# A change to a kernel

A Trainium2 kernel in raw Bass. Each change is traced through the code before it is run; then its result is given, and at the end why.

## The inputs

From the reference program:

~~~python
kernel_name = 'mk_seq_preln_d1_jaxref_r4_c6da50'
_drawn_inputs = setup_inputs
def setup_inputs(seed: int=0):
    np.random.seed(seed)
    _w = jnp.asarray
    def _L0_attn_setup():
        import jax, jax.numpy as jnp
        import numpy as np
        B, T, D = (4, 1024, 256)
        HD = 64
        H = D // HD
        C = 64
        key = jax.random.key(seed)
        k1, k2, k3 = jax.random.split(key, 3)
        out = jax.random.normal(k1, (B, T, D), jnp.float32)
        W_write = jax.random.normal(k2, (D, D), jnp.float32) * 0.03
        W_read = jax.random.normal(k3, (D, D), jnp.float32) * 0.03
        decay = jnp.full((H,), 4.6, jnp.float32)
        log_alpha = jnp.log(jnp.full((H,), 0.03, jnp.float32))
        return {'out': out, 'W_write': W_write, 'W_read': W_read, 'decay': decay, 'log_alpha': log_alpha}
    _L0_attn_in = _L0_attn_setup()
    def _L0_ffn_setup():
        import jax, jax.numpy as jnp
        import numpy as np
        NUM_EXPERTS = 8
        TOP_K = 2
        key = jax.random.key(seed)
        ks = jax.random.split(key, 6)
        B, S, D, F = (2, 512, 256, 1024)
        E = NUM_EXPERTS
        sd = 1.0 / np.sqrt(D)
        sf = 1.0 / np.sqrt(F)
        return {'x': jax.random.normal(ks[0], (B, S, D), dtype=jnp.float32), 'gate_w': jax.random.normal(ks[1], (E, D), dtype=jnp.float32) * sd, 'w1': jax.random.uniform(ks[2], (F, E, D), dtype=jnp.float32, minval=-sd, maxval=sd), 'b1': jax.random.uniform(ks[3], (E, F), dtype=jnp.float32, minval=-sd, maxval=sd), 'w2': jax.random.uniform(ks[4], (D, E, F), dtype=jnp.float32, minval=-sf, maxval=sf), 'b2': jax.random.uniform(ks[5], (E, D), dtype=jnp.float32, minval=-sf, maxval=sf)}
    _L0_ffn_in = _L0_ffn_setup()
    _d = {'L0_attn_out': _L0_attn_in['out'], 'L0_attn_W_write': _L0_attn_in['W_write'], 'L0_attn_W_read': _L0_attn_in['W_read'], 'L0_attn_decay': _L0_attn_in['decay'], 'L0_attn_log_alpha': _L0_attn_in['log_alpha'], 'L0_ffn_gate_w': _L0_ffn_in['gate_w'], 'L0_ffn_w1': _L0_ffn_in['w1'], 'L0_ffn_b1': _L0_ffn_in['b1'], 'L0_ffn_w2': _L0_ffn_in['w2'], 'L0_ffn_b2': _L0_ffn_in['b2']}
    _x0 = _d['L0_attn_out']
    _d['L0_attn_out'] = jax.random.normal(jax.random.fold_in(jax.random.key(seed), 1), (2, 2048, 256), dtype=_x0.dtype)
    del _x0
    return _d
def setup_inputs(seed=0):
    import zlib
    import numpy as np
    out = dict(_drawn_inputs(seed))
    spreads = {'L0_attn_decay': (4.599999904632568, 0.2), 'L0_attn_log_alpha': (-3.5065579414367676, 0.2)}
    factors = {'L0_ffn_b1': 8.0, 'L0_ffn_b2': 8.0}
    for name, (base, spread) in spreads.items():
        noise = np.random.default_rng([zlib.crc32(name.encode()), seed]).standard_normal(out[name].shape)
        drawn = base * np.exp(spread * noise) if base else spread * noise
        out[name] = jnp.asarray(drawn.astype(out[name].dtype))
    for name, factor in factors.items():
        out[name] = (out[name] * factor).astype(out[name].dtype)
    return out
~~~

## The kernel

This version passes the check below. Parts that the changes do not touch are left out, as marked.

~~~python
from contextlib import ExitStack
import numpy as np
import concourse.bass as bass
from concourse import mybir
F32 = mybir.dt.float32
F16 = mybir.dt.float16
BF16 = mybir.dt.bfloat16
I32 = mybir.dt.int32
U32 = mybir.dt.uint32
ALU = mybir.AluOpType
ACT = mybir.ActivationFunctionType
AX = mybir.AxisListType
P = 128
B, T, D = 2, 2048, 256
H, HD = 4, 64
E, F = 8, 1024
KD = D // P
MF = F // P
NCH = T // P
TOK = B * T
EPS = 1e-5
TILE = 256
CAP = TOK + TILE
NT = (2 * TOK + E * (TILE - 1)) // TILE
ROW = D + E + 1
WSCALE = 64.0
PIECE = 1024
NPIECE = E * 4
EW = 4 * 2 * PIECE
LAG = 5
PEEL1 = LAG + 2
CONST = {}
# ... lines 33 to 38 left out
NCONST = _at
# ... lines 40 to 60 left out
def build(nc, x, w_write, w_read, decay, log_alpha, gate_w, experts, b1, b2, const, out):
    with ExitStack() as ctx:
        def sb(name, shape, dt=F32):
            return ctx.enter_context(nc.sbuf_tensor(name, shape, dt))
        def sem(name):
            return ctx.enter_context(nc.semaphore(name))
        sent = nc.dram_tensor("sent_rows", (E * CAP + TILE, ROW), F32, kind="Internal").ap()
        x_rows = x.rearrange("b t d -> (b t) d")
        weights = sb("weights", [P, E * EW], F16)
        consts = sb("consts", [P, NCONST])
        def const_of(name, rows=P):
            a, w = CONST[name]
            return consts[0:rows, a:a + w]
        ident = const_of("ident")
        before = const_of("before")
# ... lines 76 to 88 left out
        decayC = sb("decayC", [P, KD])
# ... lines 90 to 100 left out
        tile_exp_i = tab_i[:, E + NT:E + 2 * NT]
        ARENA = 16128
        arena = sb("arena", [P, ARENA])
        at = [0]
        def carve(words):
            a = at[0]
            at[0] += words
            assert at[0] <= ARENA, at[0]
            return arena[:, a:a + words]
# ... lines 110 to 119 left out
        xmT = carve(2 * D).rearrange("p (b k t) -> p b k t", b=2, k=KD)
        row = carve(2 * 2 * ROW).rearrange("p (s b w) -> p s b w", s=2, b=2)
        state = carve(2 * D).rearrange("p (b k i) -> p b k i", b=2, k=KD)
        faded = carve(2 * D).rearrange("p (b k i) -> p b k i", b=2, k=KD)
        staged = carve(2 * PIECE).rearrange("p (b w) -> p b w", b=2)
        end_one = at[0]
        at[0] = 0
        wcur = carve(EW).bitcast(F16).rearrange("p (s w) -> p s w", s=2)
        b2_all = carve(E * D)
        tile_in = carve(2 * 2 * ROW).rearrange("p (s c w) -> p s c w", s=2, c=2)
        tileT = carve(2 * 4 * TILE // 2).bitcast(F16).rearrange("p (s k t) -> p s k t", s=2, k=4)
        act = carve(2 * 2 * TILE).rearrange("p (s w) -> p s w", s=2)
        h_hi = carve(2 * TILE).bitcast(F16).rearrange("p (s m t) -> p s m t", s=2, m=2)
        h_lo = carve(2 * TILE).bitcast(F16).rearrange("p (s m t) -> p s m t", s=2, m=2)
        yout = carve(2 * 2 * D).rearrange("p (s c d) -> p s c d", s=2, c=2)
        b1_cur = carve(2 * MF).rearrange("p (s m) -> p s m", s=2)
        b2_cur = carve(2 * D).rearrange("p (s d) -> p s d", s=2)
        gate_cur = carve(4).rearrange("p (s c) -> p s c", s=2)
        tok_cur = carve(4).bitcast(I32).rearrange("p (s c) -> p s c", s=2)
# ... lines 139 to 166 left out
        psum = ctx.enter_context(nc.psum_tensor("psum", [P, 8, 512], F32))
# ... lines 168 to 175 left out
        ps_state = psum[:, 6, :].rearrange("p (b k i) -> p b k i", b=2, k=KD)
# ... lines 177 to 185 left out
        w_in = sem("w_in")
# ... lines 187 to 189 left out
        S = {n: sem(n) for n in (
            "stats1_done", "moments1_done", "ve1_done", "rs1_done", "xn_done", "xT_ps", "xT_done", "xcol_done",
            "res_done", "keys_done", "queries_done", "val_ps", "val_done", "score_ps", "score_done",
            "read_ps", "read_done", "readcol_done", "state_ps", "state_done", "faded_done", "proj_ps",
            "x1_done", "stats2_done", "moments2_done", "ve2_done", "rs2_done", "xm_done", "hi_done", "lo_done",
            "mT_ps", "mT_done", "logit_ps", "logit_done", "top_done", "top_at_done", "shifted_done", "exp_done",
            "pick_done", "mask_done", "esum_done", "rsum_done", "masked_done", "rank_ps", "slots_done",
            "picked_done", "slot_i_done", "base_done", "gates_done", "token_done", "whi_done", "wlo_done")}
        carrier = [sem("carrier_dve"), sem("carrier_pool")]
        table_done = sem("table_done")
        table_step = sem("table_step")
        pad_out = sem("pad_out")
        b2_in = sem("b2_in")
        tile_ld = [sem(f"tile_ld{s}") for s in range(2)]
        S2 = {n: sem(n) for n in ("tileT_ps", "tileT_done", "prep_done", "wcur_done", "h_ps", "act_done",
                                  "hhi_done", "split_done", "l2_done", "ybias_done", "yout_done")}
        added = sem("added")
        block = ctx.enter_context(nc.Block())
        def is_int(n):
            return isinstance(n, int)
        def active(n, lag):
            return not is_int(n) or 0 <= n - lag < NCH
        def reached(eng, name, n):
            if not is_int(n) or n >= 0:
                eng.wait_ge(S[name], n + 1)
        def plainly(eng, *waits):
            for s, v in waits:
                if not is_int(v) or v > 0:
                    eng.wait_ge(s, v)
            if any(not is_int(v) for s, v in waits):
                eng.sem_inc(carrier[eng is nc.gpsimd], 1)
        def loaded(eng, slot_sem, n, par, each=16):
            if not is_int(n) or n >= 0:
                eng.wait_ge(slot_sem, (n - par) * (each // 2) + each)
        def stage_one(eng, step):
            for n in range(PEEL1):
                step(n, n % 2)
            trips = (NCH - 1 - PEEL1) // 2
            with eng.Fori(0, trips) as j:
                step(2 * j + PEEL1, PEEL1 % 2)
                step(2 * j + PEEL1 + 1, (PEEL1 + 1) % 2)
            for n in range(PEEL1 + 2 * trips, NCH + LAG + 1):
                step(n, n % 2)
        def stored(eng):
            for s in range(2):
                eng.wait_ge(x1_out[s], 16 * NCH // 2)
            eng.wait_ge(zrow_out, 16)
# ... lines 237 to 243 left out
        def stage_two(eng, step):
            step(-1, 1)
            step(0, 0)
            step(1, 1)
            trips = (NT - 4) // 2
            with eng.Fori(0, trips) as j:
                step(2 * j + 2, 0)
                step(2 * j + 3, 1)
            for i in range(2 + 2 * trips, NT + 1):
                step(i, i % 2)
        def has(i):
            return not is_int(i) or 0 <= i < NT
        def came(eng, name, i, per=1, k=None):
            if not is_int(i) or i >= 0:
                eng.wait_ge(S2[name], i * per + (per if k is None else k + 1))
        @block.sync
        def _(sp):
# ... lines 261 to 273 left out
            def load_x(n, par):
                reached(sp, "res_done", n - 2)
                reached(sp, "xn_done", n - 2)
                sp.dma_start(xt[:, par], both(x_rows, n)).then_inc(x_in[par], 16)
            load_x(0, 0)
            def step(n, par):
                if active(n + 1, 0):
                    load_x(n + 1, 1 - par)
                if active(n, 0):
                    reached(sp, "whi_done", n - 1)
                    reached(sp, "wlo_done", n - 1)
                    src = experts[2 * n:2 * n + 2] if is_int(n) else experts[bass.ds(2 * n, 2)]
                    sp.dma_start(staged, src.rearrange("a p w -> p a w")).then_inc(w_in, 16)
                if active(n, 3):
                    m = n - 3
                    reached(sp, "x1_done", m)
                    if active(n, 1):
                        reached(sp, "res_done", m + 2)
                    sp.dma_start(both(out, m), res_of(m)).then_inc(x1_out[1 - par], 16)
# ... lines 293 to 299 left out
            for s in range(2):
                sp.wait_ge(row_out[s], 64 * NCH // 2)
            reached(sp, "gates_done", NCH - 1)
            stored(sp)
            sp.dma_start(b2_all, b2.rearrange("(a e) d -> a (e d)", a=1).to_broadcast([P, E * D])).then_inc(b2_in, 16)
            for e in range(E):
                r = sp.value_load(pad_row_i[0:1, e:e + 1], min_val=0, max_val=E * CAP - TILE)
                sp.dma_start(sent[bass.ds(r, TILE), :].rearrange("(p c) w -> p (c w)", c=2),
                             pad[:].rearrange("p c w -> p (c w)")).then_inc(pad_out, 16)
            sp.wait_ge(pad_out, 16 * (E + 1))
            def load_tile(i, par):
                came(sp, "tileT_ps", i - 2)
                came(sp, "prep_done", i - 2)
                at_i = tile_row_i[0:1, i:i + 1] if is_int(i) else tile_row_i[0:1, bass.ds(i, 1)]
                r = sp.value_load(at_i, min_val=0, max_val=E * CAP)
                sp.dma_start(tile_in[:, par].rearrange("p c w -> p (c w)"),
                             sent[bass.ds(r, TILE), :].rearrange("(p c) w -> p (c w)", c=2)).then_inc(tile_ld[par], 16)
            def step2(i, par):
                if has(i + 2):
                    load_tile(i + 2, par)
            load_tile(0, 0)
            stage_two(sp, step2)
        @block.gpsimd
        def _(pool):
# ... lines 324 to 329 left out
            def step(n, par):
# ... lines 331 to 340 left out
                for lag, moments, ve, rs, got, mid, end, used in (
                        (0, moments1, ve1, rs1, "moments1_done", "ve1_done", "rs1_done", "xn_done"),
                        (3, moments2, ve2, rs2, "moments2_done", "ve2_done", "rs2_done", "xm_done")):
                    if active(n, lag):
                        m = n - lag
                        plainly(pool, (S[got], m + 1))
                        pool.tensor_scalar(ve, moments[:, :, 1], EPS, None, ALU.add).then_inc(S[mid], 1)
                        reached(pool, mid, m)
                        reached(pool, used, m - 1)
                        pool.tensor_tensor(rs, ve, minus_half[:].to_broadcast([P, B]), ALU.pow).then_inc(S[end], 1)
                if active(n, 2):
                    m = n - 2
                    reached(pool, "state_done", m - 1)
                    for b in range(B):
                        last = pool.tensor_tensor(faded[:, b], state[:, b],
                                                  decayC[:].unsqueeze(2).to_broadcast([P, KD, P]), ALU.mult)
                    last.then_inc(S["faded_done"], 1)
                if active(n, 0):
                    reached(pool, "xn_done", n)
                    loaded(pool, x_in[par], n, par)
                    loaded(pool, x1_out[par], n - 4, par)
                    pool.tensor_tensor(res_of(n), xt[:, par], xn[:, par], ALU.add).then_inc(S["res_done"], 1)
                if active(n, 1):
                    m = n - 1
# ... lines 365 to 382 left out
                    pool.tensor_copy(row[:, mp, :, ROW - 1].bitcast(I32), src).then_inc(S["token_done"], 1)
# ... lines 384 to 391 left out
            stage_one(pool, step)
            stored(pool)
            def step2(i, par):
                if has(i - 1):
                    for c in range(2):
                        plainly(pool, (S2["yout_done"], (i - 1) * 2 + c + 1), (added, (i - 1) * 32 + c * 16))
                        pool.indirect_dma_start(
                            out=out, out_offset=bass.IndirectOffsetOnAxis(ap=tok_cur[:, 1 - par, c:c + 1], axis=0),
                            in_=yout[:, 1 - par, c], in_offset=None, compute_op=ALU.add).then_inc(added, 16)
            stage_two(pool, step2)
            pool.wait_ge(added, 32 * NT)
        @block.scalar
        def _(a):
            a.wait_ge(const_in, 16 * 11)
            a.activation(gam[:], rates[:], ACT.Exp, scale=-1.0).then_inc(setup_act, 1)
            a.wait_ge(setup_dve, 2)
            a.activation(lng[:], gam[:], ACT.Ln).then_inc(setup_act, 1)
# ... lines 409 to 413 left out
            for k in range(KD):
                a.activation(decayQ[:, k, :], const_of("index"), ACT.Exp, scale=lng[:, H + k:H + k + 1],
                             bias=alphas[:, H + k:H + k + 1]).then_inc(setup_act, 1)
            a.activation(decayC[:], lng[:, H:H + KD], ACT.Exp, scale=float(P)).then_inc(setup_act, 1)
            a.activation(ident16[:], ident, ACT.Copy).then_inc(setup_act, 1)
            a.activation(before16[:], before, ACT.Copy).then_inc(setup_act, 1)
            def split_high(n, half):
                if half == 0:
                    a.wait_ge(w_in, 16 * n + 16)
                o = (2 * n + half) * (2 * PIECE)
                dst = weights[:, o:o + PIECE] if is_int(o) else weights[:, bass.ds(o, PIECE)]
                ins = a.activation(dst, staged[:, half], ACT.Copy, scale=WSCALE)
                if half:
                    ins.then_inc(S["whi_done"], 1)
            def step(n, par):
                if active(n, 1):
                    m = n - 1
                    reached(a, "xT_ps", m)
                    reached(a, "score_ps", m - 2)
                    reached(a, "val_ps", m - 2)
                    reached(a, "queries_done", m - 2)
                    a.activation(xnT[:, 1 - par, :, :, 0:P].rearrange("p b k t -> p (b k) t"),
                                 ps_xT.rearrange("p b k t -> p (b k) t"), ACT.Copy).then_inc(S["xT_done"], 1)
                if (active(n, 1) and n - 1 != 0) if is_int(n) else True:
                    a.activation(xnT[:, par, :, :, P:P + 1].rearrange("p b k t -> p (b k) t"),
                                 ps_xT[:, :, :, 0:1].rearrange("p b k t -> p (b k) t"),
                                 ACT.Copy).then_inc(S["xcol_done"], 1)
                if is_int(n) and n - 1 == NCH:
                    a.activation(xnT[:, par, :, :, P:P + 1].rearrange("p b k t -> p (b k) t"),
                                 zcol[:], ACT.Copy).then_inc(S["xcol_done"], 1)
                if active(n, 4):
                    m = n - 4
                    reached(a, "mT_ps", m)
                    reached(a, "logit_ps", m - 1)
                    a.activation(xmT.rearrange("p b k t -> p (b k t)"), ps_mT.rearrange("p b k t -> p (b k t)"),
                                 ACT.Copy).then_inc(S["mT_done"], 1)
                if active(n, 5):
                    m = n - 5
                    reached(a, "shifted_done", m)
                    a.activation(shifted, shifted, ACT.Exp).then_inc(S["exp_done"], 1)
                if active(n, 0):
                    split_high(n, 0)
                if active(n, 2):
                    m = n - 2
                    reached(a, "val_ps", m)
                    reached(a, "state_ps", m - 1)
                    reached(a, "read_ps", m - 1)
                    a.activation(vals, ps_val, ACT.Copy).then_inc(S["val_done"], 1)
                if active(n, 4):
                    m = n - 4
                    reached(a, "xm_done", m)
                    loaded(a, row_out[par], m - 2, par, 64)
                    a.activation(row[:, par, :, 0:D].bitcast(F16)[:, :, 0:D], xm[:, par],
                                 ACT.Copy).then_inc(S["hi_done"], 1)
                if active(n, 0):
                    split_high(n, 1)
                if active(n, 2):
                    m = n - 2
                    reached(a, "read_ps", m)
                    reached(a, "proj_ps", m - 1)
                    a.activation(readsT[:, par, :, :, 1:P + 1].rearrange("p b k t -> p (b k) t"),
                                 ps_read.rearrange("p b k t -> p (b k) t"), ACT.Copy).then_inc(S["read_done"], 1)
                    a.activation(readsT[:, 1 - par, :, :, 0:1].rearrange("p b k t -> p (b k) t"),
                                 ps_read[:, :, :, P - 1:P].rearrange("p b k t -> p (b k) t"),
                                 ACT.Copy).then_inc(S["readcol_done"], 1)
            stage_one(a, step)
            a.wait_ge(table_done, 1)
            def gelu(i, par, pair):
                s = pair % 2
                came(a, "h_ps", i, 4, pair)
                if pair == 0:
                    came(a, "prep_done", i)
                if pair >= 2:
                    came(a, "split_done", i, 4, pair - 2)
                else:
                    came(a, "split_done", i - 1, 4, pair + 2)
                for m in range(2):
                    mm = 2 * pair + m
                    last = a.activation(act[:, s, m * TILE:(m + 1) * TILE], ps_h[:, s, m], ACT.Gelu_apprx_tanh,
                                        scale=1.0 / WSCALE, bias=b1_cur[:, par, mm:mm + 1])
                last.then_inc(S2["act_done"], 1)
            def step2(i, par):
                if has(i):
                    gelu(i, par, 0)
                if has(i - 1):
                    for c in range(2):
                        came(a, "ybias_done", i - 1, 2, c)
                        a.activation(yout[:, 1 - par, c], yout[:, 1 - par, c], ACT.Copy,
                                     scale=gate_cur[:, 1 - par, c:c + 1]).then_inc(S2["yout_done"], 1)
                if has(i):
                    gelu(i, par, 1)
                if has(i + 1):
                    came(a, "tileT_ps", i + 1)
                    came(a, "h_ps", i - 1, 4, 3)
                    a.activation(tileT[:, 1 - par].rearrange("p k t -> p (k t)"),
                                 ps_tileT.rearrange("p k t -> p (k t)"), ACT.Copy).then_inc(S2["tileT_done"], 1)
                if has(i):
                    gelu(i, par, 2)
                    gelu(i, par, 3)
            stage_two(a, step2)
        @block.vector
        def _(v):
# ... lines 516 to 528 left out
            for side in range(2):
                for k in range(KD):
                    v.tensor_tensor(decayM[:, side, k, :], decayM[:, side, k, :], before, ALU.mult).then_inc(setup_dve, 1)
            v.wait_ge(setup_dve, 12)
            def split_low(n, half):
                if half == 0:
                    reached(v, "whi_done", n)
                    v.wait_ge(w_in, 16 * n + 16)
                o = (2 * n + half) * (2 * PIECE)
                hi = weights[:, o:o + PIECE] if is_int(o) else weights[:, bass.ds(o, PIECE)]
                lo = weights[:, o + PIECE:o + 2 * PIECE] if is_int(o) else weights[:, bass.ds(o + PIECE, PIECE)]
                ins = v.scalar_tensor_tensor(out=lo, in0=staged[:, half], scalar=WSCALE, in1=hi, op0=ALU.mult,
                                             op1=ALU.subtract)
                if half:
                    ins.then_inc(S["wlo_done"], 1)
            def step(n, par):
                if active(n, 5):
                    m = n - 5
# ... lines 547 to 608 left out
                        last = v.tensor_tensor(scores[:, b].rearrange("p s k t -> p s (k t)"), ps_score[:, :, b],
                                               decayM[:].rearrange("p s k t -> p s (k t)"), ALU.mult)
                    last.then_inc(S["score_done"], 1)
                if active(n, 0):
                    split_low(n, 0)
                if active(n, 3):
                    m = n - 3
                    reached(v, "rs2_done", m)
# ... lines 617 to 622 left out
                if active(n, 5):
# ... lines 624 to 635 left out
                    v.tensor_tensor(base[:], ps_total, base[:], ALU.add).then_inc(S["base_done"], 1)
# ... lines 637 to 645 left out
                    with nc.allow_low_precision(reason="whole numbers below 2**24"):
                        v.tensor_reduce(slot_i, picked[:].rearrange("p b k e -> p (b k) e"), AX.X,
                                        ALU.add).then_inc(S["slot_i_done"], 1)
                if active(n, 2):
                    m = n - 2
                    reached(v, "state_ps", m)
                    reached(v, "faded_done", m)
                    reached(v, "read_ps", m)
                    for side in range(2):
                        d = slice(side * HD, (side + 1) * HD)
                        last = v.tensor_tensor(state[d, :, :, d].rearrange("p b k i -> p (b k) i"),
                                               ps_state[d, :, :, d].rearrange("p b k i -> p (b k) i"),
                                               faded[d, :, :, d].rearrange("p b k i -> p (b k) i"), ALU.add)
                    last.then_inc(S["state_done"], 1)
                if active(n, 4):
                    m = n - 4
                    reached(v, "logit_ps", m)
                    reached(v, "top_at_done", m - 1)
                    v.tensor_copy(logit, ps_logit).then_inc(S["logit_done"], 1)
                if active(n, 0):
                    split_low(n, 1)
            stage_one(v, step)
            count = [0]
            def link(ins):
                count[0] += 1
                ins.then_inc(table_step, 1)
                v.wait_ge(table_step, count[0])
            cnt, tiles, ends = (tab[:, i * E:(i + 1) * E] for i in range(3))
            t_exp, t_end, t_off, t_row, t_cl, t_tmp = (tab[:, 3 * E + i * NT:3 * E + (i + 1) * NT] for i in range(6))
            J = TOK // TILE
# ... lines 676 to 701 left out
            for s in range(2):
                v.wait_ge(row_out[s], 64 * NCH // 2)
            reached(v, "logit_ps", NCH - 1)
            v.memset(gate_cur[:], 0.0).then_inc(table_done, 1)
            v.wait_ge(table_done, 1)
            def split(i, pair):
                s = pair % 2
                came(v, "act_done", i, 4, pair)
                if pair >= 2:
                    came(v, "l2_done", i, 4, pair - 2)
                else:
                    came(v, "l2_done", i - 1, 4, pair + 2)
                hi = h_hi[:, s].rearrange("p m t -> p (m t)")
                v.tensor_copy(hi, act[:, s]).then_inc(S2["hhi_done"], 1)
                came(v, "hhi_done", i, 4, pair)
                v.tensor_tensor(h_lo[:, s].rearrange("p m t -> p (m t)"), act[:, s], hi,
                                ALU.subtract).then_inc(S2["split_done"], 1)
            def step2(i, par):
                if has(i + 1):
                    at_i = tile_exp_i[0:1, i + 1:i + 2] if is_int(i) else tile_exp_i[0:1, bass.ds(i + 1, 1)]
                    e = v.value_load(at_i, min_val=0, max_val=E - 1)
                def fetch(part):
                    w = 2 * PIECE
                    v.tensor_copy(wcur[:, 1 - par, part * w:(part + 1) * w],
                                  weights[:, bass.ds(e * EW + part * w, w)]).then_inc(S2["wcur_done"], 1)
                if has(i):
                    split(i, 0)
                if has(i - 1):
                    for c in range(2):
                        came(v, "l2_done", i - 1, 4)
                        if is_int(i) and i == 1:
                            v.wait_ge(b2_in, 16)
                        if not is_int(i) or i >= 3:
                            v.wait_ge(added, (i - 2) * 32)
                        v.scalar_tensor_tensor(out=yout[:, 1 - par, c], in0=ps_y[:, 1 - par, c], scalar=1.0 / WSCALE,
                                               in1=b2_cur[:, 1 - par], op0=ALU.mult,
                                               op1=ALU.add).then_inc(S2["ybias_done"], 1)
                for part in range(4):
                    if has(i + 1):
                        if part == 0:
                            came(v, "l2_done", i - 1, 4)
                        fetch(part)
                    if has(i) and part < 3:
                        split(i, part + 1)
                if has(i + 1):
                    v.wait_ge(tile_ld[1 - par], ((i + 1) - (1 - par)) * 8 + 16)
                    if is_int(i) and i == -1:
                        v.wait_ge(b2_in, 16)
                    came(v, "yout_done", i - 1, 2)
                    came(v, "ybias_done", i - 1, 2)
                    if not is_int(i) or i >= 1:
                        v.wait_ge(added, i * 32)
                    v.tensor_copy(b1_cur[:, 1 - par], b1T[:].rearrange("p e m -> p (e m)")[:, bass.ds(e * MF, MF)])
                    v.tensor_copy(b2_cur[:, 1 - par], b2_all[:, bass.ds(e * D, D)])
                    for c in range(2):
                        v.tensor_copy(gate_cur[:, 1 - par, c:c + 1], tile_in[:, 1 - par, c, bass.ds(e + D, 1)])
                    v.tensor_copy(tok_cur[:, 1 - par], tile_in[:, 1 - par, :, ROW - 1].bitcast(I32)).then_inc(
                        S2["prep_done"], 1)
            stage_two(v, step2)
        @block.tensor
        def _(pe):
# ... lines 763 to 860 left out
            def first(i, par, pair):
                s = pair % 2
                if pair == 0:
                    came(pe, "wcur_done", i, 4)
                    came(pe, "tileT_done", i)
                if pair >= 2:
                    came(pe, "act_done", i, 4, pair - 2)
                else:
                    came(pe, "act_done", i - 1, 4, pair + 2)
                for mm in range(2):
                    m = 2 * pair + mm
                    n = 0
                    for k in range(KD):
                        for lo, part in ((0, k), (0, KD + k), (1, k)):
                            last = pe.matmul(ps_h[:, s, mm], w1_of(par, k, lo, m), tileT[:, par, part],
                                             start=(n == 0), stop=(n == 3 * KD - 1))
                            n += 1
                last.then_inc(S2["h_ps"], 1)
            def second(i, par, pair):
                s = pair % 2
                came(pe, "split_done", i, 4, pair)
                if pair == 0:
                    came(pe, "ybias_done", i - 2, 2)
                for mm in range(2):
                    m = 2 * pair + mm
                    for c in range(2):
                        hh = h_hi[:, s, mm, c * P:(c + 1) * P]
                        hl = h_lo[:, s, mm, c * P:(c + 1) * P]
                        for n, (lhs, lo) in enumerate(((hh, 0), (hh, 1), (hl, 0))):
                            last = pe.matmul(ps_y[:, par, c], lhs, w2_of(par, m, lo), start=(m == 0 and n == 0),
                                             stop=(m == MF - 1 and n == 2))
                last.then_inc(S2["l2_done"], 1)
            def step2(i, par):
                if has(i):
                    first(i, par, 0)
                if has(i - 1):
                    second(i - 1, 1 - par, 3)
                if has(i):
                    first(i, par, 1)
                if has(i + 1):
                    pe.wait_ge(tile_ld[1 - par], ((i + 1) - (1 - par)) * 8 + 16)
                    came(pe, "tileT_done", i)
                    for part in range(4):
                        for c in range(2):
                            words = tile_in[:, 1 - par, c, 0:D].bitcast(F16)
                            last = pe.transpose(ps_tileT[:, part, c * P:(c + 1) * P],
                                                words[:, part * P:(part + 1) * P], ident16[:])
                    last.then_inc(S2["tileT_ps"], 1)
                if has(i):
                    second(i, par, 0)
                    first(i, par, 2)
                    second(i, par, 1)
                    first(i, par, 3)
                    second(i, par, 2)
            stage_two(pe, step2)
def kernel(L0_attn_out, L0_attn_W_write, L0_attn_W_read, L0_attn_decay, L0_attn_log_alpha,
           L0_ffn_gate_w, L0_ffn_w1, L0_ffn_b1, L0_ffn_w2, L0_ffn_b2):
# ... lines 918 to 936 left out
    args = [nc.dram_tensor(f"in_{n}", v.shape, mybir.dt.from_np(v.dtype), kind="ExternalInput").ap()
            for n, v in arrays.items()]
    out = nc.dram_tensor("out", (TOK + TILE, D), F32, kind="ExternalOutput").ap()
# ... lines 940 to 943 left out
~~~

## The check

Each version is built for the chip and then run in the instruction-level simulator with its race detector on. The run must end, and the outputs must be finite and agree with the reference within bounds. A version can fail by a data race, a semaphore race, a deadlock, NaN or inf, wrong values, a read of memory that it has not written, or a refusal by the build. The simulator fills memory that was never written with NaN and refuses most reads of bytes that still belong to an earlier tile.

## Change 1, to the kernel above

~~~diff
--- before.py
+++ after.py
@@ -26,7 +26,7 @@
 WSCALE = 64.0
 PIECE = 1024
 NPIECE = E * 4
-EW = 4 * 2 * PIECE
+EW = 4 * PIECE
 LAG = 5
 PEEL1 = LAG + 2
 CONST = {}
@@ -66,7 +66,7 @@
             return ctx.enter_context(nc.semaphore(name))
         sent = nc.dram_tensor("sent_rows", (E * CAP + TILE, ROW), F32, kind="Internal").ap()
         x_rows = x.rearrange("b t d -> (b t) d")
-        weights = sb("weights", [P, E * EW], F16)
+        weights = sb("weights", [P, E * EW])
         consts = sb("consts", [P, NCONST])
         def const_of(name, rows=P):
             a, w = CONST[name]
@@ -120,17 +120,14 @@
         xmT = carve(2 * D).rearrange("p (b k t) -> p b k t", b=2, k=KD)
         row = carve(2 * 2 * ROW).rearrange("p (s b w) -> p s b w", s=2, b=2)
         state = carve(2 * D).rearrange("p (b k i) -> p b k i", b=2, k=KD)
-        faded = carve(2 * D).rearrange("p (b k i) -> p b k i", b=2, k=KD)
-        staged = carve(2 * PIECE).rearrange("p (b w) -> p b w", b=2)
         end_one = at[0]
         at[0] = 0
-        wcur = carve(EW).bitcast(F16).rearrange("p (s w) -> p s w", s=2)
-        b2_all = carve(E * D)
+        wcur = carve(2 * EW).bitcast(F16).rearrange("p (s w) -> p s w", s=2)
         tile_in = carve(2 * 2 * ROW).rearrange("p (s c w) -> p s c w", s=2, c=2)
         tileT = carve(2 * 4 * TILE // 2).bitcast(F16).rearrange("p (s k t) -> p s k t", s=2, k=4)
         act = carve(2 * 2 * TILE).rearrange("p (s w) -> p s w", s=2)
-        h_hi = carve(2 * TILE).bitcast(F16).rearrange("p (s m t) -> p s m t", s=2, m=2)
-        h_lo = carve(2 * TILE).bitcast(F16).rearrange("p (s m t) -> p s m t", s=2, m=2)
+        h_hi = carve(4 * TILE).bitcast(F16).rearrange("p (s m t) -> p s m t", s=4, m=2)
+        h_lo = carve(4 * TILE).bitcast(F16).rearrange("p (s m t) -> p s m t", s=4, m=2)
         yout = carve(2 * 2 * D).rearrange("p (s c d) -> p s c d", s=2, c=2)
         b1_cur = carve(2 * MF).rearrange("p (s m) -> p s m", s=2)
         b2_cur = carve(2 * D).rearrange("p (s d) -> p s d", s=2)
@@ -190,18 +187,18 @@
         S = {n: sem(n) for n in (
             "stats1_done", "moments1_done", "ve1_done", "rs1_done", "xn_done", "xT_ps", "xT_done", "xcol_done",
             "res_done", "keys_done", "queries_done", "val_ps", "val_done", "score_ps", "score_done",
-            "read_ps", "read_done", "readcol_done", "state_ps", "state_done", "faded_done", "proj_ps",
+            "read_ps", "read_done", "readcol_done", "state_ps", "state_done", "proj_ps",
             "x1_done", "stats2_done", "moments2_done", "ve2_done", "rs2_done", "xm_done", "hi_done", "lo_done",
             "mT_ps", "mT_done", "logit_ps", "logit_done", "top_done", "top_at_done", "shifted_done", "exp_done",
             "pick_done", "mask_done", "esum_done", "rsum_done", "masked_done", "rank_ps", "slots_done",
-            "picked_done", "slot_i_done", "base_done", "gates_done", "token_done", "whi_done", "wlo_done")}
+            "picked_done", "slot_i_done", "base_done", "gates_done", "token_done")}
         carrier = [sem("carrier_dve"), sem("carrier_pool")]
         table_done = sem("table_done")
         table_step = sem("table_step")
         pad_out = sem("pad_out")
-        b2_in = sem("b2_in")
+        b2_in = [sem(f"b2_in{s}") for s in range(2)]
         tile_ld = [sem(f"tile_ld{s}") for s in range(2)]
-        S2 = {n: sem(n) for n in ("tileT_ps", "tileT_done", "prep_done", "wcur_done", "h_ps", "act_done",
+        S2 = {n: sem(n) for n in ("tileT_ps", "tileT_done", "prep_done", "whi_done", "wcur_done", "tok_done", "h_ps", "act_done",
                                   "hhi_done", "split_done", "l2_done", "ybias_done", "yout_done")}
         added = sem("added")
         block = ctx.enter_context(nc.Block())
@@ -280,10 +277,11 @@
                 if active(n + 1, 0):
                     load_x(n + 1, 1 - par)
                 if active(n, 0):
-                    reached(sp, "whi_done", n - 1)
-                    reached(sp, "wlo_done", n - 1)
                     src = experts[2 * n:2 * n + 2] if is_int(n) else experts[bass.ds(2 * n, 2)]
-                    sp.dma_start(staged, src.rearrange("a p w -> p a w")).then_inc(w_in, 16)
+                    o = 2 * n * PIECE
+                    dst = weights[:, o:o + 2 * PIECE] if is_int(n) else weights[:, bass.ds(o, 2 * PIECE)]
+                    sp.dma_start(dst.rearrange("p (a w) -> p a w", a=2),
+                                 src.rearrange("a p w -> p a w")).then_inc(w_in, 16)
                 if active(n, 3):
                     m = n - 3
                     reached(sp, "x1_done", m)
@@ -301,7 +299,6 @@
                 sp.wait_ge(row_out[s], 64 * NCH // 2)
             reached(sp, "gates_done", NCH - 1)
             stored(sp)
-            sp.dma_start(b2_all, b2.rearrange("(a e) d -> a (e d)", a=1).to_broadcast([P, E * D])).then_inc(b2_in, 16)
             for e in range(E):
                 r = sp.value_load(pad_row_i[0:1, e:e + 1], min_val=0, max_val=E * CAP - TILE)
                 sp.dma_start(sent[bass.ds(r, TILE), :].rearrange("(p c) w -> p (c w)", c=2),
@@ -310,14 +307,18 @@
             def load_tile(i, par):
                 came(sp, "tileT_ps", i - 2)
                 came(sp, "prep_done", i - 2)
+                came(sp, "tok_done", i - 2)
                 at_i = tile_row_i[0:1, i:i + 1] if is_int(i) else tile_row_i[0:1, bass.ds(i, 1)]
                 r = sp.value_load(at_i, min_val=0, max_val=E * CAP)
                 sp.dma_start(tile_in[:, par].rearrange("p c w -> p (c w)"),
                              sent[bass.ds(r, TILE), :].rearrange("(p c) w -> p (c w)", c=2)).then_inc(tile_ld[par], 16)
+                came(sp, "ybias_done", i - 2, 2)
+                at_i = tile_exp_i[0:1, i:i + 1] if is_int(i) else tile_exp_i[0:1, bass.ds(i, 1)]
+                e = sp.value_load(at_i, min_val=0, max_val=E - 1)
+                sp.dma_start(b2_cur[:, par], b2[bass.ds(e, 1), :].to_broadcast([P, D])).then_inc(b2_in[par], 16)
             def step2(i, par):
-                if has(i + 2):
-                    load_tile(i + 2, par)
-            load_tile(0, 0)
+                if has(i + 1):
+                    load_tile(i + 1, 1 - par)
             stage_two(sp, step2)
         @block.gpsimd
         def _(pool):
@@ -348,13 +349,6 @@
                         reached(pool, mid, m)
                         reached(pool, used, m - 1)
                         pool.tensor_tensor(rs, ve, minus_half[:].to_broadcast([P, B]), ALU.pow).then_inc(S[end], 1)
-                if active(n, 2):
-                    m = n - 2
-                    reached(pool, "state_done", m - 1)
-                    for b in range(B):
-                        last = pool.tensor_tensor(faded[:, b], state[:, b],
-                                                  decayC[:].unsqueeze(2).to_broadcast([P, KD, P]), ALU.mult)
-                    last.then_inc(S["faded_done"], 1)
                 if active(n, 0):
                     reached(pool, "xn_done", n)
                     loaded(pool, x_in[par], n, par)
@@ -392,12 +386,21 @@
             stage_one(pool, step)
             stored(pool)
             def step2(i, par):
+                if is_int(i) and i == -1:
+                    copy_tokens(0, 0)
                 if has(i - 1):
                     for c in range(2):
                         plainly(pool, (S2["yout_done"], (i - 1) * 2 + c + 1), (added, (i - 1) * 32 + c * 16))
                         pool.indirect_dma_start(
                             out=out, out_offset=bass.IndirectOffsetOnAxis(ap=tok_cur[:, 1 - par, c:c + 1], axis=0),
                             in_=yout[:, 1 - par, c], in_offset=None, compute_op=ALU.add).then_inc(added, 16)
+                if has(i) and has(i + 1):
+                    copy_tokens(i + 1, 1 - par)
+            def copy_tokens(i, par):
+                pool.wait_ge(tile_ld[par], (i - par) * 8 + 16)
+                if not is_int(i) or i >= 2:
+                    pool.wait_ge(added, (i - 1) * 32)
+                pool.tensor_copy(tok_cur[:, par], tile_in[:, par, :, ROW - 1].bitcast(I32)).then_inc(S2["tok_done"], 1)
             stage_two(pool, step2)
             pool.wait_ge(added, 32 * NT)
         @block.scalar
@@ -417,14 +420,6 @@
             a.activation(decayC[:], lng[:, H:H + KD], ACT.Exp, scale=float(P)).then_inc(setup_act, 1)
             a.activation(ident16[:], ident, ACT.Copy).then_inc(setup_act, 1)
             a.activation(before16[:], before, ACT.Copy).then_inc(setup_act, 1)
-            def split_high(n, half):
-                if half == 0:
-                    a.wait_ge(w_in, 16 * n + 16)
-                o = (2 * n + half) * (2 * PIECE)
-                dst = weights[:, o:o + PIECE] if is_int(o) else weights[:, bass.ds(o, PIECE)]
-                ins = a.activation(dst, staged[:, half], ACT.Copy, scale=WSCALE)
-                if half:
-                    ins.then_inc(S["whi_done"], 1)
             def step(n, par):
                 if active(n, 1):
                     m = n - 1
@@ -451,8 +446,6 @@
                     m = n - 5
                     reached(a, "shifted_done", m)
                     a.activation(shifted, shifted, ACT.Exp).then_inc(S["exp_done"], 1)
-                if active(n, 0):
-                    split_high(n, 0)
                 if active(n, 2):
                     m = n - 2
                     reached(a, "val_ps", m)
@@ -465,8 +458,6 @@
                     loaded(a, row_out[par], m - 2, par, 64)
                     a.activation(row[:, par, :, 0:D].bitcast(F16)[:, :, 0:D], xm[:, par],
                                  ACT.Copy).then_inc(S["hi_done"], 1)
-                if active(n, 0):
-                    split_high(n, 1)
                 if active(n, 2):
                     m = n - 2
                     reached(a, "read_ps", m)
@@ -493,22 +484,42 @@
                                         scale=1.0 / WSCALE, bias=b1_cur[:, par, mm:mm + 1])
                 last.then_inc(S2["act_done"], 1)
             def step2(i, par):
+                if has(i + 1):
+                    at_i = tile_exp_i[0:1, i + 1:i + 2] if is_int(i) else tile_exp_i[0:1, bass.ds(i + 1, 1)]
+                    e = a.value_load(at_i, min_val=0, max_val=E - 1)
+                def split_high(part):
+                    if part == 0:
+                        came(a, "h_ps", i - 1, 4)
+                        if is_int(i) and i == -1:
+                            a.wait_ge(w_in, 16 * NCH)
+                    if part == 2:
+                        came(a, "l2_done", i - 1, 4)
+                    w = 2 * part * PIECE
+                    a.activation(wcur[:, 1 - par, w:w + PIECE], weights[:, bass.ds(e * EW + part * PIECE, PIECE)],
+                                 ACT.Copy, scale=WSCALE).then_inc(S2["whi_done"], 1)
+                if has(i + 1):
+                    split_high(0)
                 if has(i):
                     gelu(i, par, 0)
+                if has(i + 1):
+                    split_high(1)
+                if has(i):
+                    gelu(i, par, 1)
+                if has(i + 1):
+                    split_high(2)
+                if has(i):
+                    gelu(i, par, 2)
                 if has(i - 1):
                     for c in range(2):
                         came(a, "ybias_done", i - 1, 2, c)
                         a.activation(yout[:, 1 - par, c], yout[:, 1 - par, c], ACT.Copy,
                                      scale=gate_cur[:, 1 - par, c:c + 1]).then_inc(S2["yout_done"], 1)
-                if has(i):
-                    gelu(i, par, 1)
                 if has(i + 1):
                     came(a, "tileT_ps", i + 1)
-                    came(a, "h_ps", i - 1, 4, 3)
                     a.activation(tileT[:, 1 - par].rearrange("p k t -> p (k t)"),
                                  ps_tileT.rearrange("p k t -> p (k t)"), ACT.Copy).then_inc(S2["tileT_done"], 1)
-                if has(i):
-                    gelu(i, par, 2)
+                    split_high(3)
+                if has(i):
                     gelu(i, par, 3)
             stage_two(a, step2)
         @block.vector
@@ -530,17 +541,6 @@
                 for k in range(KD):
                     v.tensor_tensor(decayM[:, side, k, :], decayM[:, side, k, :], before, ALU.mult).then_inc(setup_dve, 1)
             v.wait_ge(setup_dve, 12)
-            def split_low(n, half):
-                if half == 0:
-                    reached(v, "whi_done", n)
-                    v.wait_ge(w_in, 16 * n + 16)
-                o = (2 * n + half) * (2 * PIECE)
-                hi = weights[:, o:o + PIECE] if is_int(o) else weights[:, bass.ds(o, PIECE)]
-                lo = weights[:, o + PIECE:o + 2 * PIECE] if is_int(o) else weights[:, bass.ds(o + PIECE, PIECE)]
-                ins = v.scalar_tensor_tensor(out=lo, in0=staged[:, half], scalar=WSCALE, in1=hi, op0=ALU.mult,
-                                             op1=ALU.subtract)
-                if half:
-                    ins.then_inc(S["wlo_done"], 1)
             def step(n, par):
                 if active(n, 5):
                     m = n - 5
@@ -609,8 +609,6 @@
                         last = v.tensor_tensor(scores[:, b].rearrange("p s k t -> p s (k t)"), ps_score[:, :, b],
                                                decayM[:].rearrange("p s k t -> p s (k t)"), ALU.mult)
                     last.then_inc(S["score_done"], 1)
-                if active(n, 0):
-                    split_low(n, 0)
                 if active(n, 3):
                     m = n - 3
                     reached(v, "rs2_done", m)
@@ -649,21 +647,19 @@
                 if active(n, 2):
                     m = n - 2
                     reached(v, "state_ps", m)
-                    reached(v, "faded_done", m)
                     reached(v, "read_ps", m)
                     for side in range(2):
                         d = slice(side * HD, (side + 1) * HD)
-                        last = v.tensor_tensor(state[d, :, :, d].rearrange("p b k i -> p (b k) i"),
-                                               ps_state[d, :, :, d].rearrange("p b k i -> p (b k) i"),
-                                               faded[d, :, :, d].rearrange("p b k i -> p (b k) i"), ALU.add)
+                        for k in range(KD):
+                            last = v.scalar_tensor_tensor(out=state[d, :, k, d], in0=state[d, :, k, d],
+                                                          scalar=decayC[d, k:k + 1], in1=ps_state[d, :, k, d],
+                                                          op0=ALU.mult, op1=ALU.add)
                     last.then_inc(S["state_done"], 1)
                 if active(n, 4):
                     m = n - 4
                     reached(v, "logit_ps", m)
                     reached(v, "top_at_done", m - 1)
                     v.tensor_copy(logit, ps_logit).then_inc(S["logit_done"], 1)
-                if active(n, 0):
-                    split_low(n, 1)
             stage_one(v, step)
             count = [0]
             def link(ins):
@@ -705,58 +701,55 @@
             v.memset(gate_cur[:], 0.0).then_inc(table_done, 1)
             v.wait_ge(table_done, 1)
             def split(i, pair):
-                s = pair % 2
                 came(v, "act_done", i, 4, pair)
-                if pair >= 2:
-                    came(v, "l2_done", i, 4, pair - 2)
-                else:
-                    came(v, "l2_done", i - 1, 4, pair + 2)
-                hi = h_hi[:, s].rearrange("p m t -> p (m t)")
-                v.tensor_copy(hi, act[:, s]).then_inc(S2["hhi_done"], 1)
+                came(v, "l2_done", i - 1, 4, pair)
+                hi = h_hi[:, pair].rearrange("p m t -> p (m t)")
+                v.tensor_copy(hi, act[:, pair % 2]).then_inc(S2["hhi_done"], 1)
                 came(v, "hhi_done", i, 4, pair)
-                v.tensor_tensor(h_lo[:, s].rearrange("p m t -> p (m t)"), act[:, s], hi,
+                v.tensor_tensor(h_lo[:, pair].rearrange("p m t -> p (m t)"), act[:, pair % 2], hi,
                                 ALU.subtract).then_inc(S2["split_done"], 1)
             def step2(i, par):
                 if has(i + 1):
                     at_i = tile_exp_i[0:1, i + 1:i + 2] if is_int(i) else tile_exp_i[0:1, bass.ds(i + 1, 1)]
                     e = v.value_load(at_i, min_val=0, max_val=E - 1)
-                def fetch(part):
-                    w = 2 * PIECE
-                    v.tensor_copy(wcur[:, 1 - par, part * w:(part + 1) * w],
-                                  weights[:, bass.ds(e * EW + part * w, w)]).then_inc(S2["wcur_done"], 1)
+                def split_low(part):
+                    came(v, "whi_done", i + 1, 4, part)
+                    w = 2 * part * PIECE
+                    v.scalar_tensor_tensor(out=wcur[:, 1 - par, w + PIECE:w + 2 * PIECE],
+                                           in0=weights[:, bass.ds(e * EW + part * PIECE, PIECE)], scalar=WSCALE,
+                                           in1=wcur[:, 1 - par, w:w + PIECE], op0=ALU.mult,
+                                           op1=ALU.subtract).then_inc(S2["wcur_done"], 1)
+                if has(i + 1):
+                    split_low(0)
                 if has(i):
                     split(i, 0)
+                if has(i + 1):
+                    split_low(1)
+                if has(i):
+                    split(i, 1)
                 if has(i - 1):
                     for c in range(2):
                         came(v, "l2_done", i - 1, 4)
-                        if is_int(i) and i == 1:
-                            v.wait_ge(b2_in, 16)
+                        v.wait_ge(b2_in[1 - par], (i - 1 - (1 - par)) * 8 + 16)
                         if not is_int(i) or i >= 3:
                             v.wait_ge(added, (i - 2) * 32)
                         v.scalar_tensor_tensor(out=yout[:, 1 - par, c], in0=ps_y[:, 1 - par, c], scalar=1.0 / WSCALE,
                                                in1=b2_cur[:, 1 - par], op0=ALU.mult,
                                                op1=ALU.add).then_inc(S2["ybias_done"], 1)
-                for part in range(4):
-                    if has(i + 1):
-                        if part == 0:
-                            came(v, "l2_done", i - 1, 4)
-                        fetch(part)
-                    if has(i) and part < 3:
-                        split(i, part + 1)
+                if has(i + 1):
+                    split_low(2)
+                if has(i):
+                    split(i, 2)
                 if has(i + 1):
                     v.wait_ge(tile_ld[1 - par], ((i + 1) - (1 - par)) * 8 + 16)
-                    if is_int(i) and i == -1:
-                        v.wait_ge(b2_in, 16)
                     came(v, "yout_done", i - 1, 2)
-                    came(v, "ybias_done", i - 1, 2)
-                    if not is_int(i) or i >= 1:
-                        v.wait_ge(added, i * 32)
+                    came(v, "act_done", i - 1, 4)
                     v.tensor_copy(b1_cur[:, 1 - par], b1T[:].rearrange("p e m -> p (e m)")[:, bass.ds(e * MF, MF)])
-                    v.tensor_copy(b2_cur[:, 1 - par], b2_all[:, bass.ds(e * D, D)])
-                    for c in range(2):
-                        v.tensor_copy(gate_cur[:, 1 - par, c:c + 1], tile_in[:, 1 - par, c, bass.ds(e + D, 1)])
-                    v.tensor_copy(tok_cur[:, 1 - par], tile_in[:, 1 - par, :, ROW - 1].bitcast(I32)).then_inc(
-                        S2["prep_done"], 1)
+                    v.tensor_copy(gate_cur[:, 1 - par], tile_in[:, 1 - par, :, bass.ds(e + D, 1)].rearrange(
+                        "p c w -> p (c w)")).then_inc(S2["prep_done"], 1)
+                    split_low(3)
+                if has(i):
+                    split(i, 3)
             stage_two(v, step2)
         @block.tensor
         def _(pe):
@@ -877,7 +870,7 @@
                             n += 1
                 last.then_inc(S2["h_ps"], 1)
             def second(i, par, pair):
-                s = pair % 2
+                s = pair
                 came(pe, "split_done", i, 4, pair)
                 if pair == 0:
                     came(pe, "ybias_done", i - 2, 2)
@@ -894,9 +887,11 @@
                 if has(i):
                     first(i, par, 0)
                 if has(i - 1):
+                    second(i - 1, 1 - par, 2)
+                if has(i):
+                    first(i, par, 1)
+                if has(i - 1):
                     second(i - 1, 1 - par, 3)
-                if has(i):
-                    first(i, par, 1)
                 if has(i + 1):
                     pe.wait_ge(tile_ld[1 - par], ((i + 1) - (1 - par)) * 8 + 16)
                     came(pe, "tileT_done", i)
@@ -907,11 +902,10 @@
                                                 words[:, part * P:(part + 1) * P], ident16[:])
                     last.then_inc(S2["tileT_ps"], 1)
                 if has(i):
+                    first(i, par, 2)
                     second(i, par, 0)
-                    first(i, par, 2)
+                    first(i, par, 3)
                     second(i, par, 1)
-                    first(i, par, 3)
-                    second(i, par, 2)
             stage_two(pe, step2)
 def kernel(L0_attn_out, L0_attn_W_write, L0_attn_W_read, L0_attn_decay, L0_attn_log_alpha,
            L0_ffn_gate_w, L0_ffn_w1, L0_ffn_b1, L0_ffn_w2, L0_ffn_b2):
~~~

### Trace

1. The hunks in order.
 - `EW` goes from 8192 to 4096; `weights` becomes F32 `[P, E*EW]`.
 - The carves of `faded`, `staged` and `b2_all` go; `wcur` takes `2 * EW` words; `h_hi`/`h_lo` get four slots.
 - `faded_done` and the old `whi_done`/`wlo_done` go; `b2_in` becomes a pair; `S2` gains `whi_done` and `tok_done`.
 - sync: expert pieces go straight to `weights`; `load_tile` runs one tile ahead and fetches `b2_cur`.
 - gpsimd: the `faded` product goes, `copy_tokens` arrives.
 - scalar: the high split moves into stage two, writing `wcur`.
 - vector: the low split likewise; the state update becomes one fused op per side and k; the prep is shortened.
 - tensor: `s = pair`, and the order of `second` calls changes.

2. Space. `weights` was 8*8192*2 = 131072 bytes per partition and is now 8*4096*4 = 131072. `wcur` was 8192 words and stays 8192. Stage two loses 2048 words and gains 2*2*256 = 1024, so it shrinks. Stage one shrinks too. If `end_one` is used in an unseen line, only its value drops.

3. Expert load. For n the destination is `o = 2*n*1024`, width 2048; NCH = 16 gives 32 pieces = 32768 words, all of `weights`. `active(n, 0)` in a loop trip is always true, since trips cover n = 7..14. Each n writes a disjoint part. The DMAs may be in flight together on `w_in`; the only wait is `a.wait_ge(w_in, 16 * NCH)` = 256, the complete total, so the Trainium skill's caution on intermediate values of a shared semaphore does not bite.

4. Are `weights` read by vector without waiting on `w_in`? `split_low(0)` waits `came(v, "whi_done", i + 1, 4, part)`, incremented by scalar after its wait on 256. At i = -1: value 0*4+1 = 1. Ordered transitively.

5. Was `decayC` seen by vector? It is written by a scalar setup activation before stage one. The old reader was gpsimd; `decayC[d, k:k+1]` is now a vector pointer scalar. Vector reaches `state_ps` of m = 0 first, which tensor signals after `val_done` from scalar, issued after the setup activations. Scalar completion order is FIFO ("strict FIFO"), and `val_done` comes after `decayC` in that queue. Vector also waits for `setup_dve` and, in unseen lines, perhaps `setup_act`. Ordering by a later scalar completion closes it, if the detector takes in-order completion; earlier uses such as `ident16` pass the same way through unseen waits.

6. State update. Old: `state = ps_state + faded`, with faded waiting on `state_done`. New: vector reads `state` written by itself one step earlier, in place. The previous write is a whole step earlier; does a wait for `state_done` of m-1 exist? The removed chain was vector `state_done` -> pool `reached(pool, "state_done", m - 1)` -> `faded_done` -> vector. Now vector waits `state_ps` of m; tensor's unseen lines produce it. The Trainium skill says the DRAIN does not make a same-engine read-after-write safe, so a semaphore path is needed. Tensor reads `state` for the read matmul (`read_ps`), which must wait for vector's update of m-1, since vector writes what tensor reads; vector then waits `reached(v, "read_ps", m)`. That restores the path through `read_ps`. The tensor lines are left out, but without that order the earlier version would have raced.

7. Operands of that op. `state[d, :, k, d]` is [64, 2, 64]; `ps_state` likewise; one PSUM input, partitions 64..127 for all on side 1, scalar in the same quadrant. Is state initialized? The old `faded` read it at m = 0, so it was initialized, and any setup wait by pool may differ from vector's; the memset is in left-out lines. Tensor's read at m = 0 precedes `read_ps`, which covers it.

8. Was `faded` of stage one the only `ps_state` guard? Accumulating PSUM release is still `state_done`.

9. Sync, first trip: `step2(-1, 1)` calls `load_tile(0, 0)`; `step2(0,0)` calls `load_tile(1, 1)`; `step2(1,1)` loads 2 into 0 and waits `tileT_ps` 1, `prep_done` 1, `tok_done` 1 and later `ybias_done` 2. `tile_in` readers are tensor, vector's gate copy and pool's tokens: all three waited. `b2_cur` is read by the ybias op for tile i-2: waited by `ybias_done`, and b2 writes wait before. Does the first `b2_cur` write overlap a stage-one buffer? It sits after `stored` and the `row_out` and `gates_done` waits, as did `tile_in` and `b2_all`. Offset: 8192 + 1060 + 1024 + 1024 + 1024 + 1024 + 1024 + 16 = 14388, ending near 14900. Stage-one layout there is partly unseen; it now ends 2560 words lower than before, where the old end was at most 16128, thus at most 13568. `b2_cur` therefore lies past every stage-one buffer.

10. Does sync have `tile_exp_i` ready? It loads `tile_row_i` from the same table; both are in `tab_i`. The pad loop reads `pad_row_i` earlier, and the wait for the table sits in left-out lines or arrives by `row_out`. `tile_exp_i` for sync is read after `tile_row_i`; whether both are covered by one wait is unseen.

11. wcur's first write. Scalar at i = -1 writes `wcur[:, 0, 0:1024]` f16 after `a.wait_ge(table_done, 1)`. Vector signals that after waiting `row_out` and `logit_ps` of 15, so stage one buffers are drained; `proj`, `x1_out` readers: `res_of` and the output DMA of stage one? The old `wcur` was written by vector after the same `table_done`, and slot 0 covered the same words 0..4095. Slot 1 (4096..8191) is likewise the same.

12. The wcur reuse. At i, scalar writes slot 1-par, last used by tile i-1. Parts: w1 at parts 0 and 1, w2 at 2 and 3? `w1_of` is in left-out lines; per expert 256*1024*2 values / 128 = 4096 words, w1 = 2048 words, w2 = 2048. Part 0 waits `h_ps` of i-1, value (i-1)*4+4; part 2 waits `l2_done` of i-1. Parts 0, 1 holding w1 fits, with each piece as [hi 1024 | lo 1024]. Vector's low writes: `whi_done` follows those waits, so they inherit them.

13. `wcur_done`: `first` pair 0 waits `came(pe, "wcur_done", i, 4)`, all four parts. Circularity? Trip i: scalar's `split_high(0)` needs `h_ps` i-1 complete. `gelu(i,0)` needs `h_ps` i*4+1, `prep_done` i. `split_high(2)` needs `l2_done` of i-1, all 4. Tensor at i: `first(i,0)`, `second(i-1,2)`, `first(i,1)`, `second(i-1,3)`. `first(i,1)` waits `act_done` of i-1 pair 3; fine. `second(i-1,3)` waits split (i-1,3), the last of vector's trip i-1. Then transposes of i+1, `first(i,2)` waits act (i,0), `second(i,0)` waits split (i,0), `first(i,3)` waits act (i,1), `second(i,1)`.

14. Scalar at i: high(0), gelu 0, high(1), gelu 1, high(2) (l2 i-1), gelu 2 (needs `first(i,2)`, split (i,0)), yout i-1 (needs ybias), tileT i+1, high(3), gelu 3. Vector at i: low 0, split 0, low 1, split 1, ybias i-1 (l2 i-1), low 2, split 2, prep, low 3, split 3. Split 2 needs gelu 2, which needs split 0: fine. Prep waits `yout_done` i-1, after gelu 2, and `act_done` i-1: fine. split(i,pair) waits `l2_done` i-1 at pair: slots 2 and 3 are released by tensor's trip i. `added` in ybias: (i-2)*32 means tile i-3 scattered, the last user of that yout slot: pool's trip i-2. No cycle.

15. `yout` read of pool and scalar `gate_cur`: prep overwrites slot 1-par used by tile i-1's yout; waits `yout_done`. `b1_cur` waits `act_done` i-1. `gelu(i,0)` alone waits `prep_done` i. The yout for tile i follows it. Good.

16. gpsimd tokens. `copy_tokens(0, 0)` at i = -1, then trip i copies i+1 to slot 1-par, just vacated by tile i-1, waiting `added` >= i*32, which covers tiles 0..i-1: 32*i. At i = 0 `has(i)` copies tile 1, no wait needed. At i = NT-1, `has(NT)` false. The scatter of tile i-1 reads tokens copied by pool two trips earlier on its own queue with no direct wait: for i = 1, copy 0 then the indirect DMA. The skill says a Pool reader of another core's writes needs a wait. Does a path exist? The scatter waits `yout_done` of i-1; that follows l2, `first(i-1)`... `tok_done` is waited only by sync, in `load_tile(i+1)` for `tok_done` i-1, whose `tile_ld` feeds the transpose of i+1, not a predecessor of yout i-1. 17. Is that a real gap? The passing code had vector write `tok_cur` and signal `prep_done`, which scalar waits on in `gelu(i, par, 0)` before `yout_done`: a complete path. That path is gone. The Trainium skill says consecutive Pool instructions are no barrier and completion gates only what waits on the semaphore. In trip t+1 the scatter of tile t waits `yout_done` and `added`, neither incremented by or after `tok_done` of t; sync's `load_tile(t + 2)` waits it, but its effects (`tile_ld` t+2) reach pool only in `copy_tokens(t + 2)`, after the scatter. The copy is one trip earlier in the queue, so values would be right in time.

18. New operands elsewhere: the gate copy `[P,2]` with a register index and both halves in one strided copy; activation input at a register offset in F32. Legal. PSUM banks in `second` are unchanged.

19. Forecast: the waits close for `wcur`, `tile_in`, `b2_cur`, `h_hi` and the state, and no cycle appears. The one access with no semaphore order is the indirect DMA's read of `tok_cur` after gpsimd's own copy. A detector that demands a semaphore there will report a data race; one that credits queue order will pass the version. The race is the likelier by a little.

Verdict before the run: it fails with a data race (chance of passing: 45 in 100).

### Result

The version failed with a data race.

~~~text
RaceCondition: Single-core race (core 0)
READ(arena) without proper synchronization with prior op WRITE(arena) which is Pool instruction #360, but this READ is only synchronized with Pool instructions through #357.
Prior Instruction I-1213 :  PL TensorCopy wait:S[added]>=1152 out=[dt.int32@arena_set+14906:[[16128, 128], [1, 2]]] in=[dt.int32@arena_set+8986:[[16128, 128], [265, 2]]]  update:S[tok_done]++1
Current Instruction I-1231 :  PL DMACopy out=[dt.float32@out_set:[[256, 4352], [1, 256]]] in=[dt.float32@arena_set+13860:[[16128, 128], [1, 256]], dt.int32@arena_set+14906:[[16128, 128], [1, 1]], R[Pool_last_index_1229]] queue=qPoolDynamic mode=Copy oob_is_err=True cce_op=AluOpType.add single_packet=False ant_dge_precooked=False  update:S[added]+=16
~~~

## Trying a fix

Step 17 names the unordered pair: I-1213 (#360) copies tile 37's tokens, I-1231 scatters them in trip 38. Earlier trips were ordered through `load_tile(i + 1)` and the transposes before `first(i, par, 2)`; `has(39)` is false. The scatter itself must wait for `tok_done`.

~~~diff
--- before.py
+++ after.py
@@ -391,5 +391,6 @@
                 if has(i - 1):
                     for c in range(2):
-                        plainly(pool, (S2["yout_done"], (i - 1) * 2 + c + 1), (added, (i - 1) * 32 + c * 16))
+                        plainly(pool, (S2["tok_done"], i), (S2["yout_done"], (i - 1) * 2 + c + 1),
+                                (added, (i - 1) * 32 + c * 16))
                         pool.indirect_dma_start(
                             out=out, out_offset=bass.IndirectOffsetOnAxis(ap=tok_cur[:, 1 - par, c:c + 1], axis=0),
~~~

Tile i-1 is copy number i, so `tok_done` >= i covers both scatters in every trip, the last two included. That copy was issued one trip earlier, so no cycle arises. The uncounted increment of tile i follows on the same queue, as with `res_done`. Space does not change. What remains is a fault in the last trips or in the values that the race stopped short of showing, a small risk. Chance of passing: 89 in 100.

The patched version passed the check.

The run confirms that waiting for `tok_done` before the scatters clears the race, with nothing else hidden behind it; the patched version was not run on a chip. The patch cures the fault and gives up no part of the change. One wait before `for c in range(2)` would serve as well. The forecast's "issued one trip earlier" is false: tile i-1 is copied in trip i-2 and scattered in trip i.

## Why change 1 failed

The rule, from the Trainium skill: Pool program order does not order its cores, so a later Pool instruction that reads partitions which a different core wrote needs a wait that follows the write's completion, or an explicit drain; the message names no cores, only that this READ is not synchronized with the copy, Pool instruction #360. Here the copy writes all 128 partitions, so all eight cores write tokens that the scatter reads. Before the change vector's `prep_done`, which scalar awaited before `yout_done`, gave that order to every tile. Chip harm is unclear (not run): the copy is tiny, and the failing scatter also waits for `added` >= 1184.

The trace in hindsight. The forecast was right. Step 17 decided it: vector's `prep_done` path is gone and the scatter does not wait for `tok_done`. Claims in steps 16 and 17 are false. Step 16: "not a predecessor of yout i-1"; tensor's transpose of tile i+1 precedes `first(i, par, 2)`, whose `h_ps` `gelu(i, par, 2)` needs before `yout_done` of i-1. Step 17: "neither incremented by or after `tok_done` of t" and "after the scatter"; through that chain `yout_done` follows `tok_done` for t up to 36. Only tiles 37 and 38 lack it. Step 17 also puts the copy "one trip earlier in the queue"; it is two, as step 16 says. The numbers in steps 2, 3, 9 and 12 recount correctly. Steps 5, 6, 10 and 12 lean on left-out lines; the patched version passes with those lines unchanged, which settles them for the check.

To carry over. When a Pool copy replaces another engine's write of an index that a later Pool DMA reads, look for a wait on the copy's semaphore, and test any indirect chain through prefetch on the last trips, where the load that carries it is no longer issued.
